# A change to a kernel

A Trainium2 kernel in raw Bass. Each change is traced through the code before it is run; then its result is given, and at the end why.

## The inputs

The reference program's inputs, by name, type and shape:

~~~text
L0_attn_x: float32 [32, 256, 128]
L0_attn_W_in: float32 [512, 128]
L0_attn_conv_w: float32 [256, 1, 4]
L0_attn_conv_b: float32 [256]
L0_attn_W_x: float32 [288, 256]
L0_attn_W_dt: float32 [256, 256]
L0_attn_b_dt: float32 [256]
L0_attn_A_log: float32 [256, 16]
L0_attn_D: float32 [256]
L0_attn_W_out: float32 [128, 256]
L0_ffn_w_gate: float32 [128, 8]
L0_ffn_w1: float32 [8, 128, 256]
L0_ffn_w3: float32 [8, 128, 256]
L0_ffn_w2: float32 [8, 256, 128]
~~~

## The kernel

This version passes the check below. Parts that the changes do not touch are left out, as marked.

~~~python
import concourse.bass as bass
from concourse import mybir
from contextlib import ExitStack
F32 = mybir.dt.float32
F32R = mybir.dt.float32r
I32 = mybir.dt.int32
U32 = mybir.dt.uint32
ALU = mybir.AluOpType
ACT = mybir.ActivationFunctionType
AX_X = mybir.AxisListType.X
P = 128
BATCH, SEQ, D = 32, 256, 128
TOKENS = BATCH * SEQ
TILES = TOKENS // P
GROUP = 512
GROUPS = TOKENS // GROUP
GT = GROUP // P
SPG = GROUP // SEQ
INNER, STATE, TAPS = 256, 16, 4
HALVES = INNER // P
EXPERTS, HID, TOP_K = 8, 256, 2
SLOTS = 512
PAIRS = TOKENS * TOP_K
MOE_TILES = (PAIRS + EXPERTS * (SLOTS - 1)) // SLOTS
EPS = 1e-5
QUARTERS = 4
FILLED = 16 * 2 * GT
QT = TILES // QUARTERS
ROW = D + EXPERTS
STEPS_A = 3
EXP_CAP = 40.0
SLOT3 = 3
REGION = TOKENS + SLOTS
CHUNKS = ((0, 1), (1, 2), (3, 1))
SETUP_AT = (5, 7, 9)
GATHERS = (7, 0, 6, 5, 1, 2, 3, 4)
EARLY = (5, 6, 7)
STORES = (0, 1, 5, 2, 6, 3, 7, 4)
ADDS_LAST = 2 * min(EARLY) + 2
CHAIN = 7
def block_kernel(nc, x, W_in, conv_w, conv_b, W_x, W_dt, b_dt, A_log, D_skip, W_out,
                 w_gate, w1, w3, w2, out):
    xs_dram = nc.dram_tensor("moe_in", (EXPERTS * REGION, ROW), F32, kind="Internal").ap()
    ys_dram = nc.dram_tensor("moe_out", (MOE_TILES * SLOTS, D), F32, kind="Internal").ap()
    ctx = ExitStack()
    with ctx:
        def sb(name, shape, dt=F32):
            return ctx.enter_context(nc.sbuf_tensor(name, shape, dt))
        def pb(name):
            return ctx.enter_context(nc.psum_tensor(name, [P, 2 * GROUP], F32))
        def sem(name):
            return ctx.enter_context(nc.semaphore(name))
        xacc = sb("xacc", [P, TILES, D])
        xnT = sb("xnT", [P, TOKENS])
        xn = sb("xn", [P, TILES * ROW])
        xn_row = xn[:, :].rearrange("p (t r) -> p t r", r=ROW)
# ... lines 57 to 67 left out
        slot_u = sb("slot_u", [P, TOP_K, TILES], U32)
        eid_i = sb("eid_i", [P, MOE_TILES], I32)
        src_i = sb("src_i", [P, MOE_TILES], I32)
        back_u = sb("back_u", [P, TOP_K, TILES], U32)
        pad_i = sb("pad_i", [P, EXPERTS], I32)
        nbdt = sb("nbdt", [P, HALVES])
        bdt05 = sb("bdt05", [P, HALVES])
        chosen = sb("chosen", [P, TOP_K, TILES, EXPERTS])
        sf = sb("sf", [P, TOP_K, TILES])
        move_row = sb("move_row", [P, EXPERTS])
        zrow = sb("zrow", [P, 1, ROW])
        tile_oh = sb("tile_oh", [P, MOE_TILES, EXPERTS])
        slot_pe = sb("slot_pe", [P, GT, EXPERTS])
        slot_p = sb("slot_p", [P, 2, GT])
        acc = sb("acc", [P, HALVES, GROUP])
        xc = sb("xc", [P, SLOT3, HALVES, GROUP])
# ... lines 84 to 92 left out
        whi = sb("whi", [P, 2, 2 * HID], F32R)
        wlo = sb("wlo", [P, 2, 2 * HID], F32R)
        xhi = sb("xhi", [P, 2, SLOTS], F32R)
        xlo = sb("xlo", [P, 2, SLOTS], F32R)
        def in_xn(at, n):
            return xn[:, at:at + n]
        w13 = [in_xn(512 * b, 512) for b in range(2)]
        w2b = [in_xn(1024 + 256 * b, 256) for b in range(2)]
        xs = [in_xn(1536 + GT * ROW * b, GT * ROW).rearrange("p (j r) -> p j r", j=GT) for b in range(2)]
        sil = in_xn(2624, 1024)
        hid = [in_xn(3648 + 1024 * b, 1024) for b in range(2)]
        yo = [in_xn(5696 + 512 * b, 512) for b in range(2)]
        def flat(t):
            return t.rearrange("p a b -> p (a b)")
        win_raw = flat(acc[:, :, :])[:, 0:512].rearrange("p (a b) -> p a b", a=4)
# ... lines 108 to 116 left out
        iot = flat(al[:, :, :])[:, 256:640].bitcast(I32)
        ones64 = flat(al[:, :, :])[:, 640:704]
        thr = flat(al[:, :, :])[:, 704:832].rearrange("p (e m) -> p e m", e=EXPERTS)
        rev = flat(al[:, :, :])[:, 832:840]
        tix = flat(al[:, :, :])[:, 840:840 + MOE_TILES]
        nte = flat(al[:, :, :])[:, 896:904]
        nti = flat(al[:, :, :])[:, 904:912]
        reg0 = flat(al[:, :, :])[:, 912:920]
        eid_f = flat(al[:, :, :])[:, 920:920 + MOE_TILES]
        row_f = flat(al[:, :, :])[:, 960:960 + MOE_TILES]
# ... lines 127 to 136 left out
        L = je(hbuf[:, 0, :])
        L2 = je(hbuf[:, 1, :])
        oh1, oh2 = chosen[:, 0], chosen[:, 1]
        msk = je(y2[:, 0, :])
        tmp = je(y2[:, 1, :])
        tot = je(sz[:, 2, 0, :])
        inc = je(sz[:, 2, 1, :])
        m1 = gbuf[:, 1, 0:64]
        m2 = gbuf[:, 1, 64:128]
        c1 = gbuf[:, 1, 128:192]
        dlt = gbuf[:, 1, 320:384]
        den = gbuf[:, 1, 384:448]
        prob = flat(xc[:, 2, :, :])[:, 936:936 + 64]
        cmp_m = flat(xc[:, 2, :, :])[:, 0:EXPERTS * 16].rearrange("p (e m) -> p e m", e=EXPERTS)
        cmp_t = flat(xc[:, 2, :, :])[:, 128:128 + MOE_TILES * EXPERTS].rearrange("p (t e) -> p t e", e=EXPERTS)
        cmp_s = flat(xc[:, 2, :, :])[:, 512:512 + MOE_TILES * EXPERTS].rearrange("p (t e) -> p t e", e=EXPERTS)
        tail = flat(xc[:, 2, :, :])[:, 896:896 + MOE_TILES]
        PA, PB, PC, PD = pb("PA"), pb("PB"), pb("PC"), pb("PD")
# ... lines 155 to 158 left out
        s_zrow = sem("s_zrow")
        s_fill = sem("s_fill")
        s_cst = sem("s_cst")
# ... lines 162 to 175 left out
        s_slot = sem("s_slot")
        s_eid = sem("s_eid")
        s_tab = sem("s_tab")
        s_back = sem("s_back")
        s_scat = sem("s_scat")
        s_xp = sem("s_xp")
        s_z = sem("s_z")
# ... lines 183 to 200 left out
        s_w13 = [sem(f"s_w13_{b}") for b in range(2)]
        s_w2 = [sem(f"s_w2_{b}") for b in range(2)]
        s_xs = [sem(f"s_xs_{b}") for b in range(2)]
        s_ys = [sem(f"s_ys_{b}") for b in range(2)]
        s_whi = sem("s_whi")
        s_wlo = sem("s_wlo")
        s_T = sem("s_T")
# ... lines 208 to 210 left out
        s_h3 = sem("s_h3")
        s_sil = sem("s_sil")
        s_hid = sem("s_hid")
        s_y = sem("s_y")
        s_yc = sem("s_yc")
        s_pe = sem("s_pe")
        s_ps = sem("s_ps")
        s_got = [sem(f"s_got_{k}") for k in range(GROUPS // 2)]
        s_store = sem("s_store")
        x_q = x.rearrange("b l d -> (b l) d").rearrange("(q j p) d -> q p j d", q=QUARTERS, p=P)
        out_t = out.rearrange("b l d -> (b l) d").rearrange("(j p) d -> p j d", p=P)
        ys_tile = ys_dram.rearrange("(t j p) d -> p t j d", p=P, j=GT)
        ctx.enter_context(nc.allow_non_contiguous_dma(reason="three vectors of 256 elements"))
        block = ctx.enter_context(nc.Block())
        def mixer(eng, step, first, last):
            def whole(g):
                step(g, g % SLOT3, g + 1 < GROUPS, 0 <= g < GROUPS, 1 <= g <= GROUPS, g >= 2)
            start = max(first, 2)
            for g in range(first, min(start, last)):
                whole(g)
            turns = max(min(last, GROUPS - 1) - start, 0) // SLOT3
            if turns:
                with eng.Fori(0, turns) as i:
                    for k in range(SLOT3):
                        step(i * SLOT3 + (start + k), (start + k) % SLOT3, True, True, True, True)
            for g in range(start + turns * SLOT3, last):
                whole(g)
        @block.sync
        def _(sp):
# ... lines 240 to 260 left out
            def load_up(t, b, first):
                e = entry(eid_i, t, EXPERTS - 1)
                row = entry(src_i, t, EXPERTS * REGION - SLOTS)
                if not first:
                    sp.wait_ge(s_whi, t - 1)
                    sp.wait_ge(s_wlo, t - 1)
                dst = w13[b].rearrange("p (a h) -> p a h", a=2)
                sp.dma_start(dst[:, 0, :], w1[bass.ds(e, 1)].rearrange("e d h -> d (e h)")).then_inc(s_w13[b], 16)
                sp.dma_start(dst[:, 1, :], w3[bass.ds(e, 1)].rearrange("e d h -> d (e h)")).then_inc(s_w13[b], 16)
                if not first:
                    sp.wait_ge(s_T, t - 1)
                    sp.wait_ge(s_pe, t - 1)
                sp.dma_start(xs[b],
                             xs_dram[bass.ds(row, SLOTS), :].rearrange("(j p) d -> p j d", p=P)).then_inc(s_xs[b], 16)
            def load_down(t, b, first):
                e = entry(eid_i, t, EXPERTS - 1)
                if not first:
                    sp.wait_ge(s_y, t - 1)
                sp.dma_start(w2b[b].rearrange("p (o k d) -> p o k d", o=1, k=HALVES),
                             w2[bass.ds(e, 1)].rearrange("e (k p) d -> p e k d", p=P)).then_inc(s_w2[b], 16)
            def store(t, b):
                sp.wait_ge(s_yc, t + 1)
                dst = ys_tile[:, t:t + 1] if isinstance(t, int) else ys_tile[:, bass.ds(t, 1)]
                sp.dma_start(dst, yo[b].rearrange("p (o j d) -> p o j d", o=1, j=GT)).then_inc(s_ys[b], 16)
            sp.wait_ge(s_eid, 1)
            sp.wait_ge(s_zrow, 1)
            for e in range(EXPERTS):
                row = entry(pad_i, e, EXPERTS * REGION - SLOTS)
                sp.dma_start(xs_dram[bass.ds(row, SLOTS), :].rearrange("(j p) d -> p j d", p=P),
                             zrow[:, :, :].broadcast_to([P, GT, ROW])).then_inc(s_fill, 16)
            sp.wait_ge(s_fill, 16 * EXPERTS)
            sp.wait_ge(s_scat, 16 * TOP_K * TILES)
            load_up(0, 0, True)
            load_down(0, 0, True)
# ... lines 295 to 297 left out
            load_up(3, 1, False)
            with sp.Fori(0, (MOE_TILES - 5) // 2) as i:
                load_down(i * 2 + 2, 0, False)
                store(i * 2, 0)
                load_up(i * 2 + 4, 0, False)
                load_down(i * 2 + 3, 1, False)
                store(i * 2 + 1, 1)
                load_up(i * 2 + 5, 1, False)
            t = MOE_TILES - 3
            load_down(t, 0, False)
            store(t - 2, 0)
            load_up(t + 2, 0, False)
            load_down(t + 1, 1, False)
            store(t - 1, 1)
            load_down(t + 2, 0, False)
            for t in range(MOE_TILES - 3, MOE_TILES):
                store(t, t % 2)
            for k in STORES:
                sp.wait_ge(s_add, 2 * k + 3)
                sp.wait_ge(s_got[k], FILLED * TOP_K)
                at = slice(2 * k * GT, (2 * k + 2) * GT)
                sp.dma_start(out_t[:, at], xacc[:, at]).then_inc(s_store, 16)
            sp.wait_ge(s_store, 16 * (GROUPS // 2))
        @block.gpsimd
        def _(gp):
            gp.memset(ident[:, :], 0.0).then_inc(s_cst, 1)
            gp.memset(tri, 0.0).then_inc(s_cst, 1)
            gp.memset(ones_pp, 1.0).then_inc(s_cst, 1)
            gp.memset(inv16, 1.0 / STATE).then_inc(s_cst, 1)
            gp.memset(ones64, 1.0).then_inc(s_cst, 1)
            gp.iota(iot[:, 0:128], [[0, EXPERTS], [SLOTS, 16]], base=0, channel_multiplier=0).then_inc(s_cst, 1)
            gp.iota(iot[:, 128:128 + EXPERTS], [[-1, EXPERTS]], base=EXPERTS, channel_multiplier=0).then_inc(s_cst, 1)
            gp.iota(iot[:, 256:256 + MOE_TILES], [[1, MOE_TILES]], base=0, channel_multiplier=0).then_inc(s_cst, 1)
            gp.iota(iot[:, 320:320 + EXPERTS], [[REGION, EXPERTS]], base=0, channel_multiplier=0).then_inc(s_cst, 1)
            gp.wait_ge(s_cst, 9)
            gp.affine_select(out=ident[:, :], in_=ident[:, :], compare_op=ALU.not_equal, fill=1.0,
                             base=0, pattern=[[-1, P]], channel_multiplier=1).then_inc(s_cst, 1)
            gp.affine_select(out=tri, in_=tri, compare_op=ALU.is_ge, fill=1.0,
                             base=0, pattern=[[-1, P]], channel_multiplier=1).then_inc(s_cst, 1)
            for n, (q0, qn) in enumerate(CHUNKS):
                gp.wait_ge(s_slot, n + 1)
                for j in range(q0 * QT, (q0 + qn) * QT):
                    for k in range(TOP_K):
                        gp.indirect_dma_start(xs_dram, bass.IndirectOffsetOnAxis(ap=slot_u[:, k, j:j + 1], axis=0),
                                              xn_row[:, j, :], None).then_inc(s_scat, 16)
            def step(t, n, b, more):
                gp.wait_ge(s_whi, t + 1)
                if not (isinstance(t, int) and t < 2):
                    gp.wait_ge(s_h3, t - 1)
                gp.tensor_tensor(wlo[:, b, :], w13[b], whi[:, b, :].bitcast(F32), ALU.subtract).then_inc(s_wlo, 1)
            step(0, 0, 0, True)
            step(1, 0, 1, True)
            with gp.Fori(0, (MOE_TILES - 3) // 2) as i:
                step(i * 2 + 2, i + 1, 0, True)
                step(i * 2 + 3, i + 1, 1, True)
            step(MOE_TILES - 1, 0, 0, False)
            gp.wait_ge(s_back, TOP_K)
            gp.wait_ge(s_ys[0], 16 * ((MOE_TILES + 1) // 2))
            gp.wait_ge(s_ys[1], 16 * (MOE_TILES // 2))
            def gather(k, c):
                if c:
                    gp.wait_ge(s_got[k], FILLED)
                elif k not in EARLY:
                    gp.wait_ge(s_add, 2 * k + 3)
                for tile in range(2 * k * GT, 2 * (k + 1) * GT):
                    gp.indirect_dma_start(
                        xacc[:, tile, :], None, ys_dram,
                        bass.IndirectOffsetOnAxis(ap=back_u[:, c, tile:tile + 1], axis=0),
                        compute_op=ALU.add).then_inc(s_got[k], 16)
            for n, k in enumerate(GATHERS):
                gather(k, 0)
                if n:
                    gather(GATHERS[n - 1], 1)
            gather(GATHERS[-1], 1)
        @block.tensor
        def _(pe):
            def setup(r):
# ... lines 375 to 394 left out
                            last = pe.matmul(PB[:, ib * 256:(ib + 1) * 256], wx_raw[:, kb, ib * P:(ib + 1) * P],
                                             wdtT[:, kb, :], start=(kb == 0), stop=(kb == 1))
                last.then_inc(s_wtp, 1)
            pe.wait_ge(s_cst, 11)
            pe.wait_ge(s_wg, 16)
            def logits(g):
                pe.wait_ge(s_xnT, g + 1)
                q = g * GT // QT
                if q >= 2:
                    pe.wait_ge(s_lcp, q - 1)
                for j in range(GT * g, GT * g + GT):
                    at = (q + 1) % 2 * 512 + j * EXPERTS
                    last = pe.matmul(PC[:, at:at + EXPERTS], xnT[:, j * P:(j + 1) * P],
                                     wg[:, :], start=True, stop=True)
                last.then_inc(s_lg, 1)
# ... lines 410 to 552 left out
        def _(act):
# ... lines 554 to 570 left out
            def softmax_exp(n):
                q0, qn = CHUNKS[n]
                J = slice(q0 * QT, (q0 + qn) * QT)
# ... lines 574 to 681 left out
        def _(ve):
            count = [0]
            def link(ins):
                count[0] += 1
                ins.then_inc(s_dve, 1)
                ve.wait_ge(s_dve, count[0])
            ve.memset(zrow[:, :, :], 0.0).then_inc(s_zrow, 1)
            ve.sem_inc(s_add, 1)
            def statistics(q):
                ve.wait_ge(s_x[q] if q else s_x0, 16)
                for j in range(QT):
                    if q == 0 and j == QT // 2:
                        ve.wait_ge(s_x[q], 16)
                    last = ve.bn_stats(st[:, j, :], xacc[:, q * QT + j, :])
                link(last)
                for j in range(QT):
                    last = ve.bn_aggr(mv[:, j, :], st[:, j, :])
                link(last)
                ve.tensor_scalar(var, mv[:, :, 1], EPS, None, ALU.add).then_inc(s_var, 1)
                ve.wait_ge(s_var, q + 1)
                ve.wait_ge(s_std, q + 1)
                link(ve.reciprocal(rst, std))
                link(ve.tensor_tensor(nrt, rst, rst, ALU.mult))
                link(ve.tensor_tensor(nrt, nrt, var, ALU.mult))
                link(ve.tensor_scalar(nrt, nrt, -0.5, 1.5, ALU.mult, ALU.add))
                link(ve.tensor_tensor(rst, rst, nrt, ALU.mult))
# ... lines 708 to 715 left out
            def norm(q):
                statistics(q)
                scale(q)
            def pick(logit, best, oh, t_, c_, shape):
                rev_b = rev.unsqueeze(1).broadcast_to(shape)
                link(ve.reduce_max(best, logit, AX_X))
                link(ve.tensor_tensor(t_, logit, best.unsqueeze(2).broadcast_to(shape), ALU.is_equal))
                link(ve.tensor_tensor(t_, t_, rev_b, ALU.mult))
                link(ve.reduce_max(c_, t_, AX_X))
                link(ve.tensor_tensor(oh, rev_b, c_.unsqueeze(2).broadcast_to(shape), ALU.is_equal))
            def take_logits(q):
                ve.wait_ge(s_lg, (q + 1) * QT // GT)
                at, Q = (q + 1) % 2 * 512, slice(q * QT, (q + 1) * QT)
                ve.tensor_copy(L[:, Q, :], je(PC[:, at:at + 512])[:, Q, :]).then_inc(s_lcp, 1)
            def chunk(n):
                q0, qn = CHUNKS[n]
                return q0 * QT, qn * QT, slice(q0 * QT, (q0 + qn) * QT)
            def choose(n):
                j0, jn, J = chunk(n)
                shape = [P, jn, EXPERTS]
                ve.wait_ge(s_lcp, (j0 + jn) // QT)
                pick(L[:, J, :], m1[:, J], oh1[:, J, :], tmp[:, J, :], c1[:, J], shape)
                link(ve.scalar_tensor_tensor(L2[:, J, :], oh1[:, J, :], -3.0e38, L[:, J, :], ALU.mult, ALU.add))
                pick(L2[:, J, :], m2[:, J], oh2[:, J, :], tmp[:, J, :], c1[:, J], shape)
                ve.tensor_tensor(msk[:, J, :], oh1[:, J, :], oh2[:, J, :], ALU.add).then_inc(s_msk, 1)
                ve.tensor_tensor(dlt[:, J], m2[:, J], m1[:, J], ALU.subtract).then_inc(s_dlt, 1)
            def place(n):
                j0, jn, J = chunk(n)
# ... lines 744 to 755 left out
                    link(ve.reduce_sum(sf[:, k, J], L2[:, J, :], AX_X))
                ve.wait_ge(s_edl, n + 1)
                link(ve.tensor_scalar(c1[:, J], den[:, J], 1.0, None, ALU.add))
                link(ve.reciprocal(prob[:, J], c1[:, J]))
                link(ve.tensor_tensor(c1[:, J], prob[:, J], den[:, J], ALU.mult))
                link(ve.tensor_tensor(L2[:, J, :], oh1[:, J, :], prob[:, J].unsqueeze(2).broadcast_to(shape), ALU.mult))
                link(ve.tensor_tensor(tmp[:, J, :], oh2[:, J, :], c1[:, J].unsqueeze(2).broadcast_to(shape), ALU.mult))
                link(ve.tensor_tensor(xn_row[:, J, D:ROW], L2[:, J, :], tmp[:, J, :], ALU.add))
                ve.tensor_copy(slot_u[:, :, J], sf[:, :, J]).then_inc(s_slot, 1)
            def chain(g, slot, part):
                prv = (slot + 2) % SLOT3
                gates = thg[:, prv]
                def step(ins):
                    ins.then_inc(s_ch, 1)
                def after(n):
                    ve.wait_ge(s_ch, g * CHAIN - CHAIN + n)
                if part == 0:
                    ve.wait_ge(s_th, g)
                    step(ve.scalar_tensor_tensor(gbuf[:, :, :], th[:, :, :], -1.0, xc[:, prv], ALU.add, ALU.mult))
                    ve.wait_ge(s_al, g)
                    step(ve.tensor_scalar(al[:, :, :], al[:, :, :], 0.01, 0.99, ALU.max, ALU.min))
                elif part == 1:
                    after(2)
                    step(ve.memset(al[:, :, :].rearrange("p a (s l) -> p a s l", s=SPG)[:, :, :, 0], 0.0))
                    ve.wait_ge(s_thg, g)
                    step(ve.scalar_tensor_tensor(gbuf[:, :, :], gates[:, 0:1, :].broadcast_to([P, HALVES, GROUP]), 1.0,
                                                 gbuf[:, :, :], ALU.add, ALU.mult))
                elif part == 2:
                    after(4)
                    step(ve.tensor_tensor_scan(hbuf[:, :, :].rearrange("p a b -> p (a b)"),
                                               al[:, :, :].rearrange("p a b -> p (a b)"),
                                               gbuf[:, :, :].rearrange("p a b -> p (a b)"), 0.0, ALU.mult, ALU.add))
                elif part == 3:
                    after(5)
                    step(ve.scalar_tensor_tensor(ybuf[:, :, :], gates[:, 1:2, :].broadcast_to([P, HALVES, GROUP]), 1.0,
                                                 hbuf[:, :, :], ALU.add, ALU.mult))
                else:
                    after(6)
                    for c_ in range(HALVES):
                        last = ve.scalar_tensor_tensor(ybuf[:, c_, :], xc[:, prv, c_, :], dsk8[:, c_:c_ + 1],
                                                       ybuf[:, c_, :], ALU.mult, ALU.add)
                    step(last)
                    after(7)
                    ve.wait_ge(s_out, g)
                    ve.tensor_tensor(y2[:, :, :], ybuf[:, :, :], sz[:, prv], ALU.mult).then_inc(s_y2, 1)
            def softplus(g):
                ve.wait_ge(s_ln, g + 1)
                for c_ in range(HALVES):
                    last = ve.scalar_tensor_tensor(ebuf[:, c_, :], PC[:, c_ * GROUP:(c_ + 1) * GROUP],
                                                   nbdt[:, c_:c_ + 1], ebuf[:, c_, :], ALU.max, ALU.add)
                last.then_inc(s_dt, 1)
            def tap(g, j, c_):
                if c_ == 0:
                    if j == 1:
                        ve.wait_ge(s_tap0, g + 2)
                    else:
                        ve.wait_ge(s_cv, g * 2 + j + 1)
                a_v = acc[:, c_, :].rearrange("p (s l) -> p s l", s=SPG)[:, :, j:SEQ]
                p_v = PA[:, c_ * GROUP:(c_ + 1) * GROUP].rearrange("p (s l) -> p s l", s=SPG)
                ins = ve.scalar_tensor_tensor(a_v, p_v[:, :, 0:SEQ - j], cw[:, c_, TAPS - 1 - j:TAPS - j],
                                              a_v, ALU.mult, ALU.add)
                if c_ == HALVES - 1:
                    ins.then_inc(s_taps if j == TAPS - 1 else s_cv, 1)
            def add_out(g):
                static = isinstance(g, int)
                ve.wait_ge(s_out, g)
                if static and (g - 2) // 2 in EARLY:
                    ve.wait_ge(s_got[(g - 2) // 2], FILLED * TOP_K)
                at = bass.ds(g * GT - 2 * GT, GT) if not static else slice((g - 2) * GT, (g - 1) * GT)
                ve.tensor_tensor(xacc[:, at, :], PB[:, 0:GROUP].rearrange("p (j d) -> p j d", j=GT),
                                 xacc[:, at, :], ALU.add).then_inc(s_add, 1)
            def mix(g, slot, a, b, c, d):
                if a:
                    tap(g, 1, 0)
# ... lines 830 to 859 left out
                    tap(g, j, 1)
                softplus(g)
            norm(0)
            ve.wait_ge(s_cst, 11)
            ve.tensor_copy(thr, iot[:, 0:128].rearrange("p (e m) -> p e m", e=EXPERTS))
            ve.tensor_copy(rev, iot[:, 128:128 + EXPERTS])
            ve.tensor_copy(tix, iot[:, 256:256 + MOE_TILES])
            link(ve.tensor_copy(reg0, iot[:, 320:320 + EXPERTS]))
            norm(1)
            take_logits(0)
            choose(0)
# ... lines 871 to 893 left out
            link(ve.scalar_tensor_tensor(row_f, tix, float(SLOTS), row_f, ALU.mult, ALU.add))
            link(ve.tensor_scalar(tail, row_f, float(EXPERTS * REGION), None, ALU.is_lt))
            link(ve.tensor_tensor(row_f, row_f, tail, ALU.mult))
            link(ve.tensor_copy(src_i[:, :], row_f))
            link(ve.tensor_scalar(eid_f, eid_f, float(EXPERTS - 1), None, ALU.min))
            link(ve.tensor_tensor(pad_f, cnt, reg0, ALU.add))
            link(ve.tensor_copy(pad_i[:, :], pad_f))
            ve.tensor_copy(eid_i[:, :], eid_f).then_inc(s_eid, 1)
            link(ve.tensor_scalar(eid_f, eid_f, -1.0, float(EXPERTS), ALU.mult, ALU.add))
            link(ve.tensor_tensor(tile_oh[:, :, :], eid_f.unsqueeze(2).broadcast_to(te), rev.unsqueeze(1).broadcast_to(te),
                                  ALU.is_equal))
            move = move_row[:, :]
            link(ve.tensor_tensor(move, nti, nte, ALU.subtract))
            ve.scalar_tensor_tensor(move, move, float(SLOTS), reg0, ALU.mult, ALU.subtract).then_inc(s_tab, 1)
            mixer(ve, mix, 0, 1)
            ve.wait_ge(s_tab, 1)
            ve.wait_ge(s_slot, len(CHUNKS))
            ve.wait_ge(s_eid, 1)
            mixer(ve, mix, 1, STEPS_A - 1)
            mixer(ve, mix_before_experts, STEPS_A - 1, STEPS_A)
            def low(t, b, first):
                ve.wait_ge(s_xhi, t + 1)
                if not first:
                    ve.wait_ge(s_h3, t - 1)
                ve.tensor_tensor(xlo[:, b, :], PD[:, 0:512], xhi[:, b, :].bitcast(F32), ALU.subtract).then_inc(s_xlo, 1)
            def glu(t, b, first):
                ve.wait_ge(s_h3, t + 1)
                ve.wait_ge(s_sil, t + 1)
                if not first:
                    ve.wait_ge(s_y, t - 1)
                ve.tensor_tensor(hid[b], sil, PB[:, :], ALU.mult).then_inc(s_hid, 1)
            def own_p(t, n, b):
                ve.wait_ge(s_xs[b], n * 16 + 16)
                if not (isinstance(t, int) and t == 0):
                    ve.wait_ge(s_ps, t)
                at = slice(t, t + 1) if isinstance(t, int) else bass.ds(t, 1)
                ve.tensor_tensor(slot_pe[:, :, :], xs[b][:, :, D:ROW],
                                 tile_oh[:, at, :].broadcast_to([P, GT, EXPERTS]), ALU.mult).then_inc(s_pe, 1)
            def sum_p(t, b):
                ve.wait_ge(s_pe, t + 1)
                if not (isinstance(t, int) and t < 2):
                    ve.wait_ge(s_yc, t - 1)
                ve.reduce_sum(slot_p[:, b, :], slot_pe[:, :, :], AX_X).then_inc(s_ps, 1)
            def scale_y(t, n, b, first):
                ve.wait_ge(s_y, t + 1)
                ve.wait_ge(s_ps, t + 1)
                if not first:
                    ve.wait_ge(s_ys[b], n * 16)
                ve.tensor_tensor(yo[b].rearrange("p (j d) -> p j d", j=GT),
                                 PD[:, 512:1024].rearrange("p (j d) -> p j d", j=GT),
                                 slot_p[:, b, :].unsqueeze(2).broadcast_to([P, GT, D]), ALU.mult).then_inc(s_yc, 1)
            def tile_step_v(t, n, b, early=False, last=False):
                glu(t, b, early)
                if not last:
                    low(t + 1, 1 - b, early and t == 0)
                    own_p(t + 1, n + b, 1 - b)
                if not (early and t == 0):
                    scale_y(t - 1, n + b - 1, 1 - b, early or (isinstance(t, int) and t < 3))
                if not last:
                    sum_p(t + 1, 1 - b)
            def back(k):
                link(ve.tensor_tensor(L2, chosen[:, k], move.unsqueeze(1).broadcast_to([P, TILES, EXPERTS]), ALU.mult))
                link(ve.reduce_sum(c1, L2, AX_X))
                link(ve.tensor_tensor(sf[:, k, :], sf[:, k, :], c1, ALU.add))
                ve.tensor_copy(back_u[:, k, :], sf[:, k, :]).then_inc(s_back, 1)
            own_p(0, 0, 0)
            sum_p(0, 0)
            held = STEPS_A - 1
            low(0, 0, True)
            chain(held, held % SLOT3, 1)
            for t in range(2):
                tile_step_v(t, t // 2, t % 2, early=True)
                chain(held, held % SLOT3, 2 + t)
            tile_step_v(2, 1, 0)
            chain(held, held % SLOT3, 4)
            with ve.Fori(0, (MOE_TILES - 5) // 2) as i:
                tile_step_v(i * 2 + 3, i + 1, 1)
                tile_step_v(i * 2 + 4, i + 2, 0)
            back(0)
            tile_step_v(MOE_TILES - 2, (MOE_TILES - 2) // 2, 1)
            back(1)
            ve.wait_ge(s_back, TOP_K)
            tile_step_v(MOE_TILES - 1, (MOE_TILES - 1) // 2, 0, last=True)
            scale_y(MOE_TILES - 1, (MOE_TILES - 1) // 2, 0, False)
            mixer(ve, mix, STEPS_A, ADDS_LAST)
            for g in range(ADDS_LAST, GROUPS + 2):
                mix(g, g % SLOT3, g + 1 < GROUPS, g < GROUPS, g <= GROUPS, True)
_INS = ['L0_attn_x', 'L0_attn_W_in', 'L0_attn_conv_w', 'L0_attn_conv_b', 'L0_attn_W_x', 'L0_attn_W_dt',
        'L0_attn_b_dt', 'L0_attn_A_log', 'L0_attn_D', 'L0_attn_W_out', 'L0_ffn_w_gate', 'L0_ffn_w1',
        'L0_ffn_w3', 'L0_ffn_w2']
_OUTS = [((BATCH, SEQ, D), 'float32')]
def kernel(**inputs):
# ... lines 986 to 991 left out
    for name in _INS:
        a = _np.ascontiguousarray(inputs[name])
        arrays[f"in_{name}_dram"] = a
        args.append(nc.dram_tensor(f"in_{name}_dram", a.shape, _mybir.dt.from_np(a.dtype), kind="ExternalInput").ap())
    for i, (shape, dtype) in enumerate(_OUTS):
        dt = _mybir.dt.from_np(_np.dtype(dtype))
        args.append(nc.dram_tensor(f"out_{i}_dram", shape, dt, kind="ExternalOutput").ap())
# ... lines 999 to 1002 left out
~~~

## The check

Each version is built for the chip and then run in the instruction-level simulator with its race detector on. The run must end, and the outputs must be finite and agree with the reference within bounds. A version can fail by a data race, a semaphore race, a deadlock, NaN or inf, wrong values, a read of memory that it has not written, or a refusal by the build. The simulator fills memory that was never written with NaN and refuses most reads of bytes that still belong to an earlier tile.

## Change 1, to the kernel above

~~~diff
--- before.py
+++ after.py
@@ -26,22 +26,27 @@
 QUARTERS = 4
 FILLED = 16 * 2 * GT
 QT = TILES // QUARTERS
-ROW = D + EXPERTS
-STEPS_A = 3
+OWN, SHARE, HOME = D, D + 2, D + 4
+ROW = D + 5
+PAD_ROWS = P
+STEPS_A = 10
 EXP_CAP = 40.0
 SLOT3 = 3
 REGION = TOKENS + SLOTS
 CHUNKS = ((0, 1), (1, 2), (3, 1))
 SETUP_AT = (5, 7, 9)
-GATHERS = (7, 0, 6, 5, 1, 2, 3, 4)
+BLOCK = 2 * GT
+BLOCKS = TILES // BLOCK
+SUMS = (5, 6, 7, 0, 1, 2, 3, 4)
 EARLY = (5, 6, 7)
-STORES = (0, 1, 5, 2, 6, 3, 7, 4)
-ADDS_LAST = 2 * min(EARLY) + 2
+STORES = (0, 1, 2, 3, 4, 5, 6, 7)
+GOTS = 4
+OUTS = 4
 CHAIN = 7
 def block_kernel(nc, x, W_in, conv_w, conv_b, W_x, W_dt, b_dt, A_log, D_skip, W_out,
                  w_gate, w1, w3, w2, out):
     xs_dram = nc.dram_tensor("moe_in", (EXPERTS * REGION, ROW), F32, kind="Internal").ap()
-    ys_dram = nc.dram_tensor("moe_out", (MOE_TILES * SLOTS, D), F32, kind="Internal").ap()
+    yt_dram = nc.dram_tensor("moe_out", (PAIRS + PAD_ROWS, D), F32, kind="Internal").ap()
     ctx = ExitStack()
     with ctx:
         def sb(name, shape, dt=F32):
@@ -68,16 +73,16 @@
         slot_u = sb("slot_u", [P, TOP_K, TILES], U32)
         eid_i = sb("eid_i", [P, MOE_TILES], I32)
         src_i = sb("src_i", [P, MOE_TILES], I32)
-        back_u = sb("back_u", [P, TOP_K, TILES], U32)
+        dst_u = sb("dst_u", [P, MOE_TILES, GT], U32)
         pad_i = sb("pad_i", [P, EXPERTS], I32)
         nbdt = sb("nbdt", [P, HALVES])
         bdt05 = sb("bdt05", [P, HALVES])
         chosen = sb("chosen", [P, TOP_K, TILES, EXPERTS])
         sf = sb("sf", [P, TOP_K, TILES])
-        move_row = sb("move_row", [P, EXPERTS])
         zrow = sb("zrow", [P, 1, ROW])
-        tile_oh = sb("tile_oh", [P, MOE_TILES, EXPERTS])
-        slot_pe = sb("slot_pe", [P, GT, EXPERTS])
+        tile_r = sb("tile_r", [P, MOE_TILES])
+        mine = sb("mine", [P, GT, TOP_K])
+        part = sb("part", [P, GT, TOP_K])
         slot_p = sb("slot_p", [P, 2, GT])
         acc = sb("acc", [P, HALVES, GROUP])
         xc = sb("xc", [P, SLOT3, HALVES, GROUP])
@@ -99,9 +104,11 @@
         w13 = [in_xn(512 * b, 512) for b in range(2)]
         w2b = [in_xn(1024 + 256 * b, 256) for b in range(2)]
         xs = [in_xn(1536 + GT * ROW * b, GT * ROW).rearrange("p (j r) -> p j r", j=GT) for b in range(2)]
-        sil = in_xn(2624, 1024)
-        hid = [in_xn(3648 + 1024 * b, 1024) for b in range(2)]
-        yo = [in_xn(5696 + 512 * b, 512) for b in range(2)]
+        sil = in_xn(2600, 1024)
+        hid = [in_xn(3624 + 1024 * b, 1024) for b in range(2)]
+        yo = [in_xn(5672 + 512 * b, 512).rearrange("p (j d) -> p j d", j=GT) for b in range(OUTS)]
+        got = [in_xn(BLOCK * TOP_K * D * b, BLOCK * TOP_K * D).rearrange("p (j k d) -> p j k d", j=BLOCK, k=TOP_K)
+               for b in range(GOTS)]
         def flat(t):
             return t.rearrange("p a b -> p (a b)")
         win_raw = flat(acc[:, :, :])[:, 0:512].rearrange("p (a b) -> p a b", a=4)
@@ -146,7 +153,6 @@
         c1 = gbuf[:, 1, 128:192]
         dlt = gbuf[:, 1, 320:384]
         den = gbuf[:, 1, 384:448]
-        prob = flat(xc[:, 2, :, :])[:, 936:936 + 64]
         cmp_m = flat(xc[:, 2, :, :])[:, 0:EXPERTS * 16].rearrange("p (e m) -> p e m", e=EXPERTS)
         cmp_t = flat(xc[:, 2, :, :])[:, 128:128 + MOE_TILES * EXPERTS].rearrange("p (t e) -> p t e", e=EXPERTS)
         cmp_s = flat(xc[:, 2, :, :])[:, 512:512 + MOE_TILES * EXPERTS].rearrange("p (t e) -> p t e", e=EXPERTS)
@@ -176,7 +182,6 @@
         s_slot = sem("s_slot")
         s_eid = sem("s_eid")
         s_tab = sem("s_tab")
-        s_back = sem("s_back")
         s_scat = sem("s_scat")
         s_xp = sem("s_xp")
         s_z = sem("s_z")
@@ -201,7 +206,7 @@
         s_w13 = [sem(f"s_w13_{b}") for b in range(2)]
         s_w2 = [sem(f"s_w2_{b}") for b in range(2)]
         s_xs = [sem(f"s_xs_{b}") for b in range(2)]
-        s_ys = [sem(f"s_ys_{b}") for b in range(2)]
+        s_ys = [sem(f"s_ys_{b}") for b in range(OUTS)]
         s_whi = sem("s_whi")
         s_wlo = sem("s_wlo")
         s_T = sem("s_T")
@@ -213,13 +218,17 @@
         s_hid = sem("s_hid")
         s_y = sem("s_y")
         s_yc = sem("s_yc")
-        s_pe = sem("s_pe")
+        s_mine = sem("s_mine")
+        s_part = sem("s_part")
         s_ps = sem("s_ps")
-        s_got = [sem(f"s_got_{k}") for k in range(GROUPS // 2)]
+        s_dst = sem("s_dst")
+        s_half = sem("s_half")
+        s_full = sem("s_full")
+        s_got = [sem(f"s_got_{k}") for k in range(BLOCKS)]
         s_store = sem("s_store")
         x_q = x.rearrange("b l d -> (b l) d").rearrange("(q j p) d -> q p j d", q=QUARTERS, p=P)
         out_t = out.rearrange("b l d -> (b l) d").rearrange("(j p) d -> p j d", p=P)
-        ys_tile = ys_dram.rearrange("(t j p) d -> p t j d", p=P, j=GT)
+        yt_t = yt_dram[0:PAIRS, :].rearrange("(t p k) d -> p t k d", p=P, k=TOP_K)
         ctx.enter_context(nc.allow_non_contiguous_dma(reason="three vectors of 256 elements"))
         block = ctx.enter_context(nc.Block())
         def mixer(eng, step, first, last):
@@ -269,7 +278,8 @@
                 sp.dma_start(dst[:, 1, :], w3[bass.ds(e, 1)].rearrange("e d h -> d (e h)")).then_inc(s_w13[b], 16)
                 if not first:
                     sp.wait_ge(s_T, t - 1)
-                    sp.wait_ge(s_pe, t - 1)
+                    sp.wait_ge(s_part, t - 1)
+                    sp.wait_ge(s_dst, t - 1)
                 sp.dma_start(xs[b],
                              xs_dram[bass.ds(row, SLOTS), :].rearrange("(j p) d -> p j d", p=P)).then_inc(s_xs[b], 16)
             def load_down(t, b, first):
@@ -278,10 +288,6 @@
                     sp.wait_ge(s_y, t - 1)
                 sp.dma_start(w2b[b].rearrange("p (o k d) -> p o k d", o=1, k=HALVES),
                              w2[bass.ds(e, 1)].rearrange("e (k p) d -> p e k d", p=P)).then_inc(s_w2[b], 16)
-            def store(t, b):
-                sp.wait_ge(s_yc, t + 1)
-                dst = ys_tile[:, t:t + 1] if isinstance(t, int) else ys_tile[:, bass.ds(t, 1)]
-                sp.dma_start(dst, yo[b].rearrange("p (o j d) -> p o j d", o=1, j=GT)).then_inc(s_ys[b], 16)
             sp.wait_ge(s_eid, 1)
             sp.wait_ge(s_zrow, 1)
             for e in range(EXPERTS):
@@ -298,26 +304,29 @@
             load_up(3, 1, False)
             with sp.Fori(0, (MOE_TILES - 5) // 2) as i:
                 load_down(i * 2 + 2, 0, False)
-                store(i * 2, 0)
                 load_up(i * 2 + 4, 0, False)
                 load_down(i * 2 + 3, 1, False)
-                store(i * 2 + 1, 1)
                 load_up(i * 2 + 5, 1, False)
             t = MOE_TILES - 3
             load_down(t, 0, False)
-            store(t - 2, 0)
             load_up(t + 2, 0, False)
             load_down(t + 1, 1, False)
-            store(t - 1, 1)
             load_down(t + 2, 0, False)
-            for t in range(MOE_TILES - 3, MOE_TILES):
-                store(t, t % 2)
+            def fetch(n):
+                k = SUMS[n]
+                if n >= GOTS:
+                    sp.wait_ge(s_full, n - GOTS + 1)
+                sp.dma_start(got[n % GOTS], yt_t[:, k * BLOCK:(k + 1) * BLOCK]).then_inc(s_got[k], 16)
+            for b in range(OUTS):
+                sp.wait_ge(s_ys[b], 16 * GT * len(range(b, MOE_TILES, OUTS)))
+            for n in range(BLOCKS):
+                fetch(n)
             for k in STORES:
+                sp.wait_ge(s_full, SUMS.index(k) + 1)
                 sp.wait_ge(s_add, 2 * k + 3)
-                sp.wait_ge(s_got[k], FILLED * TOP_K)
-                at = slice(2 * k * GT, (2 * k + 2) * GT)
+                at = slice(k * BLOCK, (k + 1) * BLOCK)
                 sp.dma_start(out_t[:, at], xacc[:, at]).then_inc(s_store, 16)
-            sp.wait_ge(s_store, 16 * (GROUPS // 2))
+            sp.wait_ge(s_store, 16 * BLOCKS)
         @block.gpsimd
         def _(gp):
             gp.memset(ident[:, :], 0.0).then_inc(s_cst, 1)
@@ -329,7 +338,9 @@
             gp.iota(iot[:, 128:128 + EXPERTS], [[-1, EXPERTS]], base=EXPERTS, channel_multiplier=0).then_inc(s_cst, 1)
             gp.iota(iot[:, 256:256 + MOE_TILES], [[1, MOE_TILES]], base=0, channel_multiplier=0).then_inc(s_cst, 1)
             gp.iota(iot[:, 320:320 + EXPERTS], [[REGION, EXPERTS]], base=0, channel_multiplier=0).then_inc(s_cst, 1)
-            gp.wait_ge(s_cst, 9)
+            gp.iota(iot[:, 136:136 + TILES], [[TOP_K * P, TILES]], base=0, channel_multiplier=TOP_K).then_inc(s_cst, 1)
+            gp.iota(iot[:, 200:201], [[0, 1]], base=PAIRS, channel_multiplier=1).then_inc(s_cst, 1)
+            gp.wait_ge(s_cst, 11)
             gp.affine_select(out=ident[:, :], in_=ident[:, :], compare_op=ALU.not_equal, fill=1.0,
                              base=0, pattern=[[-1, P]], channel_multiplier=1).then_inc(s_cst, 1)
             gp.affine_select(out=tri, in_=tri, compare_op=ALU.is_ge, fill=1.0,
@@ -340,35 +351,20 @@
                     for k in range(TOP_K):
                         gp.indirect_dma_start(xs_dram, bass.IndirectOffsetOnAxis(ap=slot_u[:, k, j:j + 1], axis=0),
                                               xn_row[:, j, :], None).then_inc(s_scat, 16)
-            def step(t, n, b, more):
-                gp.wait_ge(s_whi, t + 1)
-                if not (isinstance(t, int) and t < 2):
-                    gp.wait_ge(s_h3, t - 1)
-                gp.tensor_tensor(wlo[:, b, :], w13[b], whi[:, b, :].bitcast(F32), ALU.subtract).then_inc(s_wlo, 1)
-            step(0, 0, 0, True)
-            step(1, 0, 1, True)
-            with gp.Fori(0, (MOE_TILES - 3) // 2) as i:
-                step(i * 2 + 2, i + 1, 0, True)
-                step(i * 2 + 3, i + 1, 1, True)
-            step(MOE_TILES - 1, 0, 0, False)
-            gp.wait_ge(s_back, TOP_K)
-            gp.wait_ge(s_ys[0], 16 * ((MOE_TILES + 1) // 2))
-            gp.wait_ge(s_ys[1], 16 * (MOE_TILES // 2))
-            def gather(k, c):
-                if c:
-                    gp.wait_ge(s_got[k], FILLED)
-                elif k not in EARLY:
+            for t in range(MOE_TILES):
+                gp.wait_ge(s_dst, t + 1)
+                gp.wait_ge(s_yc, t + 1)
+                for j in range(GT):
+                    gp.indirect_dma_start(yt_dram, bass.IndirectOffsetOnAxis(ap=dst_u[:, t, j:j + 1], axis=0),
+                                          yo[t % OUTS][:, j, :], None, bounds_check=PAIRS - 1, oob_is_err=False).then_inc(s_ys[t % OUTS], 16)
+            for n, k in enumerate(SUMS):
+                at = slice(k * BLOCK, (k + 1) * BLOCK)
+                gp.wait_ge(s_got[k], 16)
+                if k not in EARLY:
                     gp.wait_ge(s_add, 2 * k + 3)
-                for tile in range(2 * k * GT, 2 * (k + 1) * GT):
-                    gp.indirect_dma_start(
-                        xacc[:, tile, :], None, ys_dram,
-                        bass.IndirectOffsetOnAxis(ap=back_u[:, c, tile:tile + 1], axis=0),
-                        compute_op=ALU.add).then_inc(s_got[k], 16)
-            for n, k in enumerate(GATHERS):
-                gather(k, 0)
-                if n:
-                    gather(GATHERS[n - 1], 1)
-            gather(GATHERS[-1], 1)
+                gp.tensor_tensor(xacc[:, at, :], got[n % GOTS][:, :, 0, :], xacc[:, at, :], ALU.add).then_inc(s_half, 1)
+                gp.wait_ge(s_half, n + 1)
+                gp.tensor_tensor(xacc[:, at, :], got[n % GOTS][:, :, 1, :], xacc[:, at, :], ALU.add).then_inc(s_full, 1)
         @block.tensor
         def _(pe):
             def setup(r):
@@ -395,7 +391,7 @@
                             last = pe.matmul(PB[:, ib * 256:(ib + 1) * 256], wx_raw[:, kb, ib * P:(ib + 1) * P],
                                              wdtT[:, kb, :], start=(kb == 0), stop=(kb == 1))
                 last.then_inc(s_wtp, 1)
-            pe.wait_ge(s_cst, 11)
+            pe.wait_ge(s_cst, 13)
             pe.wait_ge(s_wg, 16)
             def logits(g):
                 pe.wait_ge(s_xnT, g + 1)
@@ -685,7 +681,6 @@
                 count[0] += 1
                 ins.then_inc(s_dve, 1)
                 ve.wait_ge(s_dve, count[0])
-            ve.memset(zrow[:, :, :], 0.0).then_inc(s_zrow, 1)
             ve.sem_inc(s_add, 1)
             def statistics(q):
                 ve.wait_ge(s_x[q] if q else s_x0, 16)
@@ -734,9 +729,9 @@
                 j0, jn, J = chunk(n)
                 shape = [P, jn, EXPERTS]
                 ve.wait_ge(s_lcp, (j0 + jn) // QT)
-                pick(L[:, J, :], m1[:, J], oh1[:, J, :], tmp[:, J, :], c1[:, J], shape)
+                pick(L[:, J, :], m1[:, J], oh1[:, J, :], tmp[:, J, :], xn_row[:, J, OWN], shape)
                 link(ve.scalar_tensor_tensor(L2[:, J, :], oh1[:, J, :], -3.0e38, L[:, J, :], ALU.mult, ALU.add))
-                pick(L2[:, J, :], m2[:, J], oh2[:, J, :], tmp[:, J, :], c1[:, J], shape)
+                pick(L2[:, J, :], m2[:, J], oh2[:, J, :], tmp[:, J, :], xn_row[:, J, OWN + 1], shape)
                 ve.tensor_tensor(msk[:, J, :], oh1[:, J, :], oh2[:, J, :], ALU.add).then_inc(s_msk, 1)
                 ve.tensor_tensor(dlt[:, J], m2[:, J], m1[:, J], ALU.subtract).then_inc(s_dlt, 1)
             def place(n):
@@ -756,11 +751,8 @@
                     link(ve.reduce_sum(sf[:, k, J], L2[:, J, :], AX_X))
                 ve.wait_ge(s_edl, n + 1)
                 link(ve.tensor_scalar(c1[:, J], den[:, J], 1.0, None, ALU.add))
-                link(ve.reciprocal(prob[:, J], c1[:, J]))
-                link(ve.tensor_tensor(c1[:, J], prob[:, J], den[:, J], ALU.mult))
-                link(ve.tensor_tensor(L2[:, J, :], oh1[:, J, :], prob[:, J].unsqueeze(2).broadcast_to(shape), ALU.mult))
-                link(ve.tensor_tensor(tmp[:, J, :], oh2[:, J, :], c1[:, J].unsqueeze(2).broadcast_to(shape), ALU.mult))
-                link(ve.tensor_tensor(xn_row[:, J, D:ROW], L2[:, J, :], tmp[:, J, :], ALU.add))
+                link(ve.reciprocal(xn_row[:, J, SHARE], c1[:, J]))
+                link(ve.tensor_tensor(xn_row[:, J, SHARE + 1], xn_row[:, J, SHARE], den[:, J], ALU.mult))
                 ve.tensor_copy(slot_u[:, :, J], sf[:, :, J]).then_inc(s_slot, 1)
             def chain(g, slot, part):
                 prv = (slot + 2) % SLOT3
@@ -820,7 +812,7 @@
                 static = isinstance(g, int)
                 ve.wait_ge(s_out, g)
                 if static and (g - 2) // 2 in EARLY:
-                    ve.wait_ge(s_got[(g - 2) // 2], FILLED * TOP_K)
+                    ve.wait_ge(s_full, SUMS.index((g - 2) // 2) + 1)
                 at = bass.ds(g * GT - 2 * GT, GT) if not static else slice((g - 2) * GT, (g - 1) * GT)
                 ve.tensor_tensor(xacc[:, at, :], PB[:, 0:GROUP].rearrange("p (j d) -> p j d", j=GT),
                                  xacc[:, at, :], ALU.add).then_inc(s_add, 1)
@@ -860,11 +852,15 @@
                     tap(g, j, 1)
                 softplus(g)
             norm(0)
-            ve.wait_ge(s_cst, 11)
+            ve.wait_ge(s_cst, 13)
             ve.tensor_copy(thr, iot[:, 0:128].rearrange("p (e m) -> p e m", e=EXPERTS))
             ve.tensor_copy(rev, iot[:, 128:128 + EXPERTS])
             ve.tensor_copy(tix, iot[:, 256:256 + MOE_TILES])
-            link(ve.tensor_copy(reg0, iot[:, 320:320 + EXPERTS]))
+            ve.tensor_copy(reg0, iot[:, 320:320 + EXPERTS])
+            ve.tensor_copy(xn_row[:, :, HOME], iot[:, 136:136 + TILES])
+            link(ve.memset(zrow[:, :, :], 0.0))
+            ve.tensor_copy(zrow[:, 0, HOME:HOME + 1], iot[:, 200:201]).then_inc(s_zrow, 1)
+            ve.wait_ge(s_zrow, 1)
             norm(1)
             take_logits(0)
             choose(0)
@@ -894,17 +890,14 @@
             link(ve.scalar_tensor_tensor(row_f, tix, float(SLOTS), row_f, ALU.mult, ALU.add))
             link(ve.tensor_scalar(tail, row_f, float(EXPERTS * REGION), None, ALU.is_lt))
             link(ve.tensor_tensor(row_f, row_f, tail, ALU.mult))
+            link(ve.tensor_scalar(tail, tail, -1.0, 1.0, ALU.mult, ALU.add))
+            link(ve.scalar_tensor_tensor(row_f, tail, cnt[:, 0:1], row_f, ALU.mult, ALU.add))
             link(ve.tensor_copy(src_i[:, :], row_f))
             link(ve.tensor_scalar(eid_f, eid_f, float(EXPERTS - 1), None, ALU.min))
             link(ve.tensor_tensor(pad_f, cnt, reg0, ALU.add))
             link(ve.tensor_copy(pad_i[:, :], pad_f))
             ve.tensor_copy(eid_i[:, :], eid_f).then_inc(s_eid, 1)
-            link(ve.tensor_scalar(eid_f, eid_f, -1.0, float(EXPERTS), ALU.mult, ALU.add))
-            link(ve.tensor_tensor(tile_oh[:, :, :], eid_f.unsqueeze(2).broadcast_to(te), rev.unsqueeze(1).broadcast_to(te),
-                                  ALU.is_equal))
-            move = move_row[:, :]
-            link(ve.tensor_tensor(move, nti, nte, ALU.subtract))
-            ve.scalar_tensor_tensor(move, move, float(SLOTS), reg0, ALU.mult, ALU.subtract).then_inc(s_tab, 1)
+            ve.tensor_scalar(tile_r[:, :], eid_f, -1.0, float(EXPERTS), ALU.mult, ALU.add).then_inc(s_tab, 1)
             mixer(ve, mix, 0, 1)
             ve.wait_ge(s_tab, 1)
             ve.wait_ge(s_slot, len(CHUNKS))
@@ -922,61 +915,82 @@
                 if not first:
                     ve.wait_ge(s_y, t - 1)
                 ve.tensor_tensor(hid[b], sil, PB[:, :], ALU.mult).then_inc(s_hid, 1)
-            def own_p(t, n, b):
+            def low_w(t, b, first):
+                ve.wait_ge(s_whi, t + 1)
+                if not first:
+                    ve.wait_ge(s_h3, t - 1)
+                ve.tensor_tensor(wlo[:, b, :], w13[b], whi[:, b, :].bitcast(F32), ALU.subtract).then_inc(s_wlo, 1)
+            def tile_at(t):
+                return slice(t, t + 1) if isinstance(t, int) else bass.ds(t, 1)
+            def match(t, n, b, first):
                 ve.wait_ge(s_xs[b], n * 16 + 16)
-                if not (isinstance(t, int) and t == 0):
+                if not first:
+                    ve.wait_ge(s_part, t)
+                    ve.wait_ge(s_dst, t)
+                ve.tensor_tensor(mine[:, :, :], xs[b][:, :, OWN:OWN + TOP_K],
+                                 tile_r[:, tile_at(t)].unsqueeze(2).broadcast_to([P, GT, TOP_K]),
+                                 ALU.is_equal).then_inc(s_mine, 1)
+            def share(t, b, first):
+                ve.wait_ge(s_mine, t + 1)
+                if not first:
                     ve.wait_ge(s_ps, t)
-                at = slice(t, t + 1) if isinstance(t, int) else bass.ds(t, 1)
-                ve.tensor_tensor(slot_pe[:, :, :], xs[b][:, :, D:ROW],
-                                 tile_oh[:, at, :].broadcast_to([P, GT, EXPERTS]), ALU.mult).then_inc(s_pe, 1)
-            def sum_p(t, b):
-                ve.wait_ge(s_pe, t + 1)
-                if not (isinstance(t, int) and t < 2):
+                ve.tensor_tensor(part[:, :, :], mine[:, :, :], xs[b][:, :, SHARE:SHARE + TOP_K],
+                                 ALU.mult).then_inc(s_part, 1)
+                ve.tensor_tensor(dst_u[:, tile_at(t), :], mine[:, :, 1].unsqueeze(1), xs[b][:, :, HOME].unsqueeze(1),
+                                 ALU.add).then_inc(s_dst, 1)
+            def sum_p(t, b, first):
+                ve.wait_ge(s_part, t + 1)
+                if not first:
                     ve.wait_ge(s_yc, t - 1)
-                ve.reduce_sum(slot_p[:, b, :], slot_pe[:, :, :], AX_X).then_inc(s_ps, 1)
-            def scale_y(t, n, b, first):
+                ve.reduce_sum(slot_p[:, b, :], part[:, :, :], AX_X).then_inc(s_ps, 1)
+            def scale_y(t, b, ring, used):
                 ve.wait_ge(s_y, t + 1)
                 ve.wait_ge(s_ps, t + 1)
-                if not first:
-                    ve.wait_ge(s_ys[b], n * 16)
-                ve.tensor_tensor(yo[b].rearrange("p (j d) -> p j d", j=GT),
-                                 PD[:, 512:1024].rearrange("p (j d) -> p j d", j=GT),
+                if used is not None:
+                    ve.wait_ge(s_ys[ring], used * (16 * GT))
+                ve.tensor_tensor(yo[ring], PD[:, 512:1024].rearrange("p (j d) -> p j d", j=GT),
                                  slot_p[:, b, :].unsqueeze(2).broadcast_to([P, GT, D]), ALU.mult).then_inc(s_yc, 1)
-            def tile_step_v(t, n, b, early=False, last=False):
+            def tile_step_v(t, n, b, ring, used, early=False, last=False):
+                if not last:
+                    low_w(t + 1, 1 - b, early and t == 0)
                 glu(t, b, early)
                 if not last:
+                    match(t + 1, n + b, 1 - b, False)
                     low(t + 1, 1 - b, early and t == 0)
-                    own_p(t + 1, n + b, 1 - b)
+                    share(t + 1, 1 - b, False)
                 if not (early and t == 0):
-                    scale_y(t - 1, n + b - 1, 1 - b, early or (isinstance(t, int) and t < 3))
+                    scale_y(t - 1, 1 - b, ring, used)
                 if not last:
-                    sum_p(t + 1, 1 - b)
-            def back(k):
-                link(ve.tensor_tensor(L2, chosen[:, k], move.unsqueeze(1).broadcast_to([P, TILES, EXPERTS]), ALU.mult))
-                link(ve.reduce_sum(c1, L2, AX_X))
-                link(ve.tensor_tensor(sf[:, k, :], sf[:, k, :], c1, ALU.add))
-                ve.tensor_copy(back_u[:, k, :], sf[:, k, :]).then_inc(s_back, 1)
-            own_p(0, 0, 0)
-            sum_p(0, 0)
+                    sum_p(t + 1, 1 - b, early and t == 0)
+            def static_step_v(t):
+                u = t - 1
+                tile_step_v(t, t // 2, t % 2, u % OUTS, u // OUTS if u >= OUTS else None, t < 2, t == MOE_TILES - 1)
+            match(0, 0, 0, True)
+            share(0, 0, True)
+            sum_p(0, 0, True)
+            low_w(0, 0, True)
             held = STEPS_A - 1
             low(0, 0, True)
             chain(held, held % SLOT3, 1)
             for t in range(2):
-                tile_step_v(t, t // 2, t % 2, early=True)
+                static_step_v(t)
                 chain(held, held % SLOT3, 2 + t)
-            tile_step_v(2, 1, 0)
+            static_step_v(2)
             chain(held, held % SLOT3, 4)
-            with ve.Fori(0, (MOE_TILES - 5) // 2) as i:
-                tile_step_v(i * 2 + 3, i + 1, 1)
-                tile_step_v(i * 2 + 4, i + 2, 0)
-            back(0)
-            tile_step_v(MOE_TILES - 2, (MOE_TILES - 2) // 2, 1)
-            back(1)
-            ve.wait_ge(s_back, TOP_K)
-            tile_step_v(MOE_TILES - 1, (MOE_TILES - 1) // 2, 0, last=True)
-            scale_y(MOE_TILES - 1, (MOE_TILES - 1) // 2, 0, False)
-            mixer(ve, mix, STEPS_A, ADDS_LAST)
-            for g in range(ADDS_LAST, GROUPS + 2):
+            opening = 2 * OUTS - 1
+            turns = (MOE_TILES - 1 - opening) // OUTS
+            for t in range(3, opening):
+                static_step_v(t)
+            with ve.Fori(0, turns) as i:
+                for k in range(OUTS):
+                    u = opening - 1 + k
+                    tile_step_v(i * OUTS + (opening + k), i * (OUTS // 2) + (opening + k) // 2, (opening + k) % 2,
+                                u % OUTS, i + u // OUTS)
+            for t in range(opening + turns * OUTS, MOE_TILES):
+                static_step_v(t)
+            t = MOE_TILES - 1
+            scale_y(t, t % 2, t % OUTS, t // OUTS)
+            for g in range(STEPS_A, GROUPS + 2):
                 mix(g, g % SLOT3, g + 1 < GROUPS, g < GROUPS, g <= GROUPS, True)
 _INS = ['L0_attn_x', 'L0_attn_W_in', 'L0_attn_conv_w', 'L0_attn_conv_b', 'L0_attn_W_x', 'L0_attn_W_dt',
         'L0_attn_b_dt', 'L0_attn_A_log', 'L0_attn_D', 'L0_attn_W_out', 'L0_ffn_w_gate', 'L0_ffn_w1',
~~~

### Trace

1. Hunks, in order.
 - Constants: `ROW` 136→133, with columns OWN 128–129, SHARE 130–131, HOME 132; `STEPS_A` 3→10; BLOCK=8, BLOCKS=8, GOTS=OUTS=4; `ADDS_LAST` gone.
 - DRAM: `ys_dram` becomes `yt_dram` of PAIRS+128 rows.
 - SBUF: `back_u`, `move_row`, `tile_oh`, `slot_pe` leave; `dst_u`, `tile_r`, `mine`, `part` enter. Overlays on `xn` move; `prob` goes.
 - Semaphores: `s_back`, `s_pe` leave; `s_mine`, `s_part`, `s_dst`, `s_half`, `s_full` enter; four `s_ys`, eight `s_got`.
 - SP: stores of tiles go, `fetch` enters. Pool: two iotas; `wlo` work leaves; scatter and final sums enter. PE and Vector: `s_cst` 13.
 - Vector: zrow moves, choices and shares go to `xn_row`, tail handling, `low_w`, `match`, `share`, a ring of four in `scale_y`, static last mixer steps.

2. Sizes. TILES=64, PAIRS=16384, MOE_TILES=20472//512=39. `xn` holds 64*133=8512 elements. xs: 1536+2*532=2600; sil ends 3624; hid ends 5672; yo ends 5672+2048=7720. got: 4*2048=8192. All fit. Total SBUF shrinks (tile_oh 1248 B and 768 B of xn leave; dst_u 624 B and small tiles enter).

3. Constants semaphore. Five memsets and six iotas give 11, two selects give 13. `gp.wait_ge(s_cst, 11)` precedes the selects; PE and Vector wait 13. New iota ranges 136:200 and 200:201 lie between 128:136 and 256:295, so nothing is overwritten. Whether an unprinted line waits on 11 cannot be seen.

4. Who writes each row column before the scatter? Columns 0–127 come from `scale` (left out). OWN and OWN+1 come from `pick`'s `reduce_max(c_, t_, AX_X)`; SHARE from `reciprocal`, SHARE+1 from the linked multiply; HOME from `ve.tensor_copy(xn_row[:, :, HOME], iot[:, 136:136 + TILES])` after the wait. The multiply is linked before `slot_u` raises `s_slot`, and Pool waits for `s_slot`. All 133 columns are written.

5. zrow: the memset is linked, HOME is then copied with `.then_inc(s_zrow, 1)`, and SP waits for `s_zrow`. One increment, one meaning. The memset cannot wipe the later HOME value.

6. Destination arithmetic. HOME = 256*j + 2*p. `yt_t` is "(t p k) d", so pair row = (t*128+p)*2+k, which agrees. OWN holds 8−e (rev counts 8..1), and `tile_r` is 8−eid. `mine[:, :, 1]` is 1 exactly for a second choice. Filler rows have OWN 0, never 1..8, so share 0 and destination PAIRS+p, dropped by `bounds_check=PAIRS - 1, oob_is_err=False`.

7. Do unused tail tiles now overwrite real rows? Formerly row 0 was read, with eid clamped to 7; here that would match tokens whose other choice is expert 7. The new lines set tail to 1−tail and row_f to row_f+tail*cnt0, which is the start of expert 0's padding of 512 rows. All 512 rows are filler, hence dropped. A live last tile reads fewer than cnt+512 rows, also covered by padding. Each pair is therefore written once, so `fetch` meets no unwritten row.

8. `match`/`share`/`sum_p`. match(1): `s_xs[1]`≥16, s_part≥1, s_dst≥1. share(1): s_mine≥2, s_ps≥1. sum_p(1) is first. In step t=1: match(2) at s_xs[0]≥32, scale_y(0), then sum_p(2) waits s_yc≥1, just supplied. Middle t=20: sum_p(21) needs s_yc≥20, and scale_y(19) makes 20. Last t=38 does no successor; the final scale_y(38) follows. Reuse of mine and part has its waits.

9. Loading xs. load_up(t) waits s_part and s_dst ≥t−1, so share(t−2), the last Vector reader of that buffer, is done. `s_T` covers PE. w13 keeps s_whi and s_wlo. The overlay is safe.

10. Ring of yo. opening=7, turns=(39−1−7)//4=7, so the loop covers t=7..34 and 35..38 follow. At i, k: u=6+4i+k, ring (6+k)%4, used i+(6+k)//4 = u//4; u=6 waits 64 on ring 2, u=33 (i=6, k=3) waits 8*64 on ring 1. Each use raises 4*16=64. A ring slot's next scatter cannot be issued before its previous 64 has arrived, so no increment of a later use fills the wait. The DMA page's warning about shared semaphores is met, because each wait demands the full sum.

11. Moved `wlo`. Pool's waits s_whi t+1 and s_h3 t−1 travel to `low_w`. low_w(t+1) now stands before glu(t) on Vector. Can ScalarE's rounding of tile t+1 wait on glu(t)? whi's slot needs h3(t−1), already past; load_up(t+1) needs wlo≥t and part≥t, both issued by step t−1. The order inside ScalarE's `tile_step`, `round_w` and inside PE's own steps is left out, so this cannot be fully closed; the printed dependences show no cycle.

12. Overlay of got on working buffers. SP waits `16 * GT * len(range(b, MOE_TILES, OUTS))`: 640, 640, 640, 576. All 39 scatters are complete; each followed s_yc, which followed PE's y and Vector's reads of sil, w13 and xs. No reader remains.

13. Final sums. fetch 4..7 wait s_full 1..4. SUMS 0–2 are blocks 5–7, needing no s_add; n=3 is block 0, needing s_add 3, long reached; n=7 is block 4, needing 11, reached at g=11. Vector first waits s_full at g=12 (value 1), then 2 at g=14, 3 at g=16. Is there a cycle? g=11 waits on no s_full, and sums 0–2 wait on no add. It closes. Both Pool adds on a block are separated by `gp.wait_ge(s_half, n + 1)`. Pool touches only SBUF.

14. Does a dynamic `add_out` skip a needed wait? mixer(1,9): whole(1), two turns g=2..7, whole(8). Then g=9 alone. Dynamic g touches groups 0–5, none in EARLY; g=10..17 are static and do wait.

15. Held step: held=9, slot 0, prv 2; chain counts 7 per g, base 9*7−7=56. Parts 1..4 keep their order. `mix` on the other engines is left out.

16. Stores: block 0 waits s_full≥4 and s_add≥3; block 5 s_full≥1 and s_add≥13; block 7 s_add≥17, made at g=17. s_store reaches 128. Every output tile has both expert parts and the mixer part.

17. Weighing: no printed line yields a fault. The riskiest new access is the scatter to `yt_dram` through `dst_u`; filler goes out of bounds, closed by `bounds_check` and the tail line with `cnt[:, 0:1]`. The remaining doubt lies in step 11's unseen engine order. The forecast is a pass.

Verdict before the run: it passes the check (chance of passing: 76 in 100).

### Result

The version passed the check.

## Why change 1 passed

A near version failed with a data race:

~~~text
RaceCondition: Single-core race (core 0)
WRITE(moe_out) without proper synchronization with prior op WRITE(moe_out) that updates s_ys_0 to 96, but this WRITE only waited on s_ys_0 >= 64. Both are SDMA packets (numbered per (queue, engine) ring, over the whole run, in the order their producers registered them): prior is packet #145 on SWDGE queue 0 (qPoolDynamic) engine 2; current is packet #146 on SWDGE queue 0 (qPoolDynamic) engine 2: same ring (engine 2), but no packet from #145 up to (not including) #146 carries DMB or WB, and a bit on the later packet itself orders nothing before it. Remedy: DMB or WB on the earlier packet (or on [cut]
[cut]
~~~

From that version to this one:

~~~diff
--- before.py
+++ after.py
@@ -357,5 +357,5 @@
                 for j in range(GT):
                     gp.indirect_dma_start(yt_dram, bass.IndirectOffsetOnAxis(ap=dst_u[:, t, j:j + 1], axis=0),
-                                          yo[t % OUTS][:, j, :], None).then_inc(s_ys[t % OUTS], 16)
+                                          yo[t % OUTS][:, j, :], None, bounds_check=PAIRS - 1, oob_is_err=False).then_inc(s_ys[t % OUTS], 16)
             for n, k in enumerate(SUMS):
                 at = slice(k * BLOCK, (k + 1) * BLOCK)
~~~

The easiest place to break is the filler row. Every padding row takes HOME = PAIRS + p from `zrow`, and its OWN columns are 0, so `mine` stays 0 and `dst_u` is PAIRS + p. A tile with padding in two of its four 128-row pieces therefore names the same `moe_out` row in two scatters. Pool waits on `s_dst` and `s_yc` once per tile and issues the four with nothing between them.

The near version lacked `bounds_check=PAIRS - 1, oob_is_err=False`, and those writes landed. A ring slot gains 64 per tile, so `s_ys_0` reaching 96 is the second scatter of tile 4. The later write had only 64 behind it, so it is likely the third or fourth of that tile.

The DMA page states the rule: DMAs on one queue or engine are not ordered, only the completion semaphore orders them. The message says the same of its two packets.

With the bound, indices 16384 to 16511 are dropped. The rows left are one per token and choice, provided tail tiles read only filler, which the added `cnt[:, 0:1]` line supplies. `fetch` reads only `yt_dram[0:PAIRS, :]`, so the near race likely spoiled no output (not run). The earlier kernel stored whole tiles to distinct rows.

On a chip. No chip run of this version is shown, and a pass in the simulator leaves that open.

The trace in hindsight. Step 6 decided it: filler rows get PAIRS+p and are dropped by `bounds_check=PAIRS - 1`; step 7 adds that each pair is written once. Neither says that the filler rows repeat across the unordered scatters of one tile, which is what the bound prevents.

Step 14 is false in "g=10..17 are static and do wait": all eight are static, but `(g - 2) // 2 in EARLY` holds only for g=12..17; g=10 and g=11 belong to block 4 and skip that wait, as step 13 relies on.

Step 12 says "All 39 scatters", but 39 is the number of tiles: each issues four scatters, 156 in all, and the sums 640, 640, 640 and 576 cover them. The other recounted numbers hold. Steps 3, 11 and 15 leaned on left-out lines; the pass settles their doubts about the 13 count, the `low_w` order and the held step for the simulator.

To carry over. When stores by tile become indirect scatters, work out where padding rows go: if several scatters name the same spare row, put a completion wait between them or drop the row with a bound.
